# A change to a kernel

A Trainium2 kernel in raw Bass. Each change is traced through the code before it is run; then its result is given, and at the end why.

## The inputs

From the reference program:

~~~python
kernel_name = 'mk_gnn_preln_d4_gnn_r32_960b0e'
~~~

The reference program's inputs, by name, type and shape:

~~~text
x: float32 [3125, 64]
src: int32 [50000]
dst: int32 [50000]
edge_attr_32: float32 [50000, 32]
edge_type_16: int32 [50000]
edge_type_8: int32 [50000]
L0_gnn_weight: float32 [16, 64, 64]
L1_gnn_W_l: float32 [64, 64]
L1_gnn_b_l: float32 [64]
L1_gnn_W_r: float32 [64, 64]
L2_gnn_w1: float32 [160, 64]
L2_gnn_b1: float32 [64]
L2_gnn_w2: float32 [64, 64]
L2_gnn_b2: float32 [64]
L2_gnn_w3: float32 [128, 64]
L2_gnn_b3: float32 [64]
L2_gnn_w4: float32 [64, 64]
L2_gnn_b4: float32 [64]
L2_gnn_gamma: float32 [64]
L2_gnn_beta: float32 [64]
L3_gnn_rule_ids: int32 [4]
L3_gnn_W_r: float32 [8, 64, 64]
L3_gnn_Wq_w: float32 [64, 64]
L3_gnn_Wq_bias: float32 [64]
L3_gnn_Wk_w: float32 [192, 64]
L3_gnn_Wk_bias: float32 [64]
L3_gnn_rule_emb: float32 [32, 64]
L3_gnn_bias: float32 [64]
L3_gnn_ln_g: float32 [64]
L3_gnn_ln_b: float32 [64]
~~~

## The kernel

This version passes the check below. Parts that the changes do not touch are left out, as marked.

~~~python
import concourse.bass as bass
from concourse import mybir
from contextlib import ExitStack
P = 128
SG = 8
def network(nc, a, out, N, E):
    fp32, i32, bf16 = mybir.dt.float32, mybir.dt.int32, mybir.dt.bfloat16
    ALU, ACT = mybir.AluOpType, mybir.ActivationFunctionType
    AX = mybir.AxisListType.X
    PE_ = mybir.EngineType.PE
    SP_ = mybir.EngineType.SP
    DVE_, ACT_ = mybir.EngineType.DVE, mybir.EngineType.Activation
    D = a["x"].shape[1]
    ED = a["edge_attr_32"].shape[1]
    R0 = a["L0_gnn_weight"].shape[0]
    R3 = a["L3_gnn_W_r"].shape[0]
    NR = a["L3_gnn_rule_ids"].shape[0]
    TE = -(-E // P)
    TN = -(-N // P)
    SLOTS = -(-(TE + TN - 1) // (2 * SG)) * 2 * SG
    G = SLOTS // SG
    SC = -(-SLOTS // P)
    NT = TN + 1
    assert NT % 2 == 0 and SLOTS - (TE + TN - 1) <= 1 and G % 2 == 0
    M = NT // 2
    C = NT * D
# ... lines 27 to 30 left out
    with ctx:
# ... lines 32 to 41 left out
        table1_d = dram("table1", (NT * P, D))
        table2_d = dram("table2", (NT * P, D))
        table3_d = dram("table3", (NT * P, R3 * 2 * D))
# ... lines 45 to 47 left out
        W = D + 1
        PIECES = (16, 16, 12, 8)
        FIRST = [sum(PIECES[:c]) for c in range(len(PIECES))]
        START = [SG * f for f in FIRST]
        ROWS_OF = [SG * n for n in PIECES]
        flat = sb("flat", [P, SLOTS * D])
        values = flat[:, 0:2 * P * W].rearrange("p (s d) -> p s d", d=W)
        taken = [0]
        def early(rows_, shape, dt=fp32):
# ... lines 57 to 59 left out
            x = flat[0:rows_, taken[0]:taken[0] + n]
            taken[0] += n
            assert taken[0] <= SLOTS * (D - 3)
            if dt != fp32:
                x = x.bitcast(dt)
            if len(shape) == 1:
                return x
# ... lines 67 to 72 stand in the diff
        iota_slot = sb("iota_slot", [P, SC])
        iota_tile = sb("iota_tile", [P, SC])
        iota_p = sb("iota_p", [P, 1])
        iota_node = sb("iota_node", [P, NT])
        zeros = sb("zeros", [P, 512])
        fill_i = early(1, [2 * P], i32)
        zero_i = early(1, [P], i32)
# ... lines 80 to 90 left out
        wr3 = sb("wr3", [P, R3, D])
# ... lines 92 to 96 left out
        rule_ids = sb("rule_ids", [NR, 1], i32)
        rule_rows = sb("rule_rows", [NR, D])
# ... lines 99 to 101 left out
        rel_key = sb("rel_key", [P, R3, D])
        def row(name, t0=0, t1=NT):
# ... lines 104 to 117 left out
        tile_idx1 = early(P, [TE], i32)
        tile_idx3 = sb("tile_idx3", [P, TE], i32)
# ... lines 120 to 124 left out
        uvT = sb("uvT", [P, 3 * C])
# ... lines 126 to 139 left out
        TG = -(-TE // SG)
        TRING = PLACES // SG
# ... lines 142 to 145 left out
        oh = sb("oh", [P, 2, SG, P])
# ... lines 147 to 152 left out
        msg = sb("msg", [P, 2, SG, D])
# ... lines 154 to 163 left out
        ps = ctx.enter_context(nc.psum_tensor("ps", [P, 4096], fp32))
        acc = ps[:, 0:2048]
# ... lines 166 to 179 left out
        assert TN % CH == 0 and src_oh_at + BINS * BIN <= taken[0] and (2 * PICK + PICK) * P <= M * P
        src_oh = flat[:, src_oh_at:src_oh_at + BINS * BIN].bitcast(bf16).rearrange("p (q t k) -> p q t k", q=BINS, t=CH)
# ... lines 182 to 187 left out
        drop = sb("drop", [1, 1])
        drop_b = sb("drop_b", [P, 1])
        rescale = sb("rescale", [P, NT])
# ... lines 191 to 197 stand in the diff
        wqk = early(P, [2 * NR])
        bqk = early(P, [NR])
# ... lines 200 to 205 left out
        assert 8 < M <= 16 and M * P + 2 * NR * M <= 2048
        def pair(name):
            return paired[:, PAIRS.index(name), :]
# ... lines 209 to 211 left out
        assert all((SHIFT + PITCH * n) // 512 == (SHIFT + PITCH * n + W - 1) // 512 for n in range(NT)) and SHIFT + PITCH * NT <= 2048
        mixed = acc[:, SHIFT:SHIFT + PITCH * NT].rearrange("p (t d) -> p t d", d=PITCH)
        QR = D + NR
# ... lines 215 to 217 left out
        KEPT = (PIECES[LAST - 1] * SG) * W
        assert KEPT + WIDE - W + ROWS_OF[LAST] * WIDE <= 2 * P * W
        padded = flat[:, KEPT + WIDE - W:KEPT + WIDE - W + ROWS_OF[LAST] * WIDE]
# ... lines 221 to 232 left out
        def s(name):
            if name not in S:
                S[name] = sem(name)
            return S[name]
        for name in ("init", "const", "scratch", "x_in", "weights", "dst_in", "dve"):
            s(name)
        tile_gat = [s(f"tiles_gathered{b}") for b in range(TRING)]
# ... lines 240 to 244 left out
        assert G % RING == 0
# ... lines 246 to 252 left out
        def slot_places(engine, g):
            return loaded(engine, slot_row[0:1, g, 1, :], (PLACES - 1) * W)
        def slot_places3(engine, g):
            return loaded(engine, slot_row[0:1, g, 2, :], (PLACES - 1) * 2 * D)
        def tiles_in(k):
            return min(SG, TE - k * SG)
# ... lines 259 to 270 stand in the diff
            for g in range(G):
                step(g, g % RING, G - g)
        BIG, FAR = 1e38, 2.0 ** 20
        def chunk(eng, c, step):
            for lg in range(PIECES[c]):
                step(FIRST[c] + lg, lg, lg % RING, PIECES[c] - lg)
        def summed(c, lg, left):
# ... lines 278 to 281 left out
            if c == 2:
                once = PIECES[c] - RING
                return [FIRST[c - 1] + lg] if lg < once else [FIRST[c - 1] + once + 2 * (lg - once) + k for k in range(2)]
            return [FIRST[c - 1] + 2 * lg + k for k in range(2)] if 2 * lg < PIECES[c - 1] else []
        def half_of(c, lg, b, left, k):
            return b % 2 if c < 2 or (c == 2 and left > RING) else k
        assert PIECES == (16, 16, 12, 8) and sum(PIECES) == G and SC == 4 and RING == 4
# ... lines 289 to 293 left out
        for q in range(2):
            hf = slice(q * D, (q + 1) * D)
# ... lines 296 to 318 left out
        def _(sp):
# ... lines 320 to 327 left out
            for j, name in enumerate(("src", "edge_type_16", "edge_type_8")):
                sp.dma_start(tile_pack[:, j, 0:SC - 1, :], a[name][0:(SC - 1) * P * P].rearrange("(c p k) -> p c k", p=P, k=P)).then_inc(s("tiles_in"), 16)
                sp.dma_start(tile_pack[0:TE - 1 - (SC - 1) * P, j, SC - 1, :],
                             a[name][(SC - 1) * P * P:full].rearrange("(p k) -> p k", k=P)).then_inc(s("tiles_in"), 16)
                sp.dma_start(tile_pack[TE - 1 - (SC - 1) * P:TE - (SC - 1) * P, j, SC - 1, 0:ELAST], a[name][full:E].unsqueeze(0)).then_inc(s("tiles_in"), 16)
            dflat = dst_d.rearrange("t k -> (t k)")
            sp.dma_start(dflat[1:E + 1].rearrange("(p k) -> p k", k=E // 16), a["dst"].rearrange("(p k) -> p k", k=E // 16)).then_inc(s("scratch"), 16)
            for j, name in enumerate(("src", "dst", "edge_type_16", "edge_type_8")):
                sp.dma_start(pack_d[0:TE - 1, j * P:(j + 1) * P], a[name][0:full].rearrange("(t k) -> t k", k=P)).then_inc(s("scratch"), 16)
                sp.dma_start(pack_d[TE - 1:TE, j * P:j * P + ELAST], a[name][full:E].unsqueeze(0)).then_inc(s("scratch"), 16)
# ... lines 338 to 341 left out
            def table_out(l, n, b, table):
                sp.wait_ge(s("tabA"), NT * l + n + 1)
                sp.wait_ge(s("tabB"), NT * l + n + 1)
                sp.dma_start(table[bass.ds(n * P, P), :], stage[:, b, :]).then_inc(tab[b], 16)
# ... lines 346 to 353 left out
            sp.dma_start(ea_d[E:TE * P, :].rearrange("n d -> (n d)").unsqueeze(0), zeros[0:1, :].unsqueeze(1).broadcast_to([1, (TE * P - E) * ED // 512, 512])).then_inc(s("ea_scratch"), 16)
# ... lines 355 to 364 left out
            def plain_table(src_, table, signal, count):
                for k, (t0, t1) in enumerate(HALVES):
                    sp.wait_ge(s(signal), count + k)
                    sp.dma_start(table[t0 * P:t1 * P, :].rearrange("(t p) d -> p t d", p=P), part(src_, t0, t1)).then_inc(s("plain_table_out"), 16)
            def src_in(q, b):
                first = (q + 1) * 2 * SG + 2 * SG - PICK
                sp.dma_start(src_row[:, b], src_d[first:first + PICK, :].rearrange("t k -> (t k)").unsqueeze(0).broadcast_to([P, PICK * P])).then_inc(srcs[b], 16)
# ... lines 372 to 374 left out
            plain_table(h[:], table1_d, "h", 3)
# ... lines 376 to 378 left out
            plain_table(u, table2_d, "plain_table", 1)
# ... lines 380 to 382 left out
            def drow_in(k, g, b):
                sp.wait_ge(s("ohT"), k * G + g + 1)
                sp.dma_start(drow[:, b], drel_d[bass.ds(g * SG, SG), :].rearrange("t k -> (t k)").unsqueeze(0).broadcast_to([P, SG * P])
                             .rearrange("p (s k) -> p s k", s=SG)).then_inc(drows[b], 16)
            sp.wait_ge(s("ea_slot_out"), 16 * SC)
# ... lines 388 to 393 stand in the diff
            sp.wait_ge(s("x_done"), 1)
            sp.dma_start(out[0:HALVES[0][1] * P, :].rearrange("(t p) d -> p t d", p=P), part(xs, *HALVES[0])).then_inc(s("stored"), 16)
            sp.wait_ge(s("x_done"), 2)
# ... lines 397 to 400 left out
        def _(pool):
            nc.gpsimd.iota(iota_n[:], pattern=[[1, P]], base=0, channel_multiplier=0, allow_small_or_imprecise_dtypes=True).then_inc(s("const"), 1)
# ... lines 403 to 407 left out
            nc.gpsimd.memset(ident[:], 0.0).then_inc(s("ident0"), 1)
            pool.wait_ge(s("ident0"), 1)
            nc.gpsimd.affine_select(out=ident[:], in_=ident[:], compare_op=ALU.not_equal, fill=1.0, base=0,
# ... lines 411 to 413 left out
            pool.dma_start(dflat[0:1].unsqueeze(0), fill_i[0:1, 0:1]).then_inc(s("scratch_fill"), 16)
            pool.dma_start(dflat[E + 1:(TE + 1) * P].unsqueeze(0), fill_i[0:1, 0:(TE + 1) * P - E - 1]).then_inc(s("scratch_fill"), 16)
# ... lines 416 to 419 left out
            for c in range(SC):
                n = min(P, SLOTS - START[c])
                at_ = bass.IndirectOffsetOnAxis(ap=slot_ti[0:n, c:c + 1], axis=0)
# ... lines 423 to 433 stand in the diff
                if g >= TRING:
                    pool.wait_ge(s("used"), g - TRING + 3 + 3)
                gather_tiles(0, g, table0_d.rearrange("n (r d) -> (n r) d", d=D), lambda p: got0[:, p, 0:D], tile_idx0)
                if g in TAKE_EA:
# ... lines 438 to 441 left out
                    nc.gpsimd.indirect_dma_start(ea_rows[0:ROWS_OF[c], :], None, ea_d.rearrange("(t e) d -> t (e d)", e=P),
                                                 bass.IndirectOffsetOnAxis(ap=slot_ti[0:ROWS_OF[c], c:c + 1], axis=0)).then_inc(s("ea_taken"), 16)
            pool.wait_ge(s("weights"), NW)
            nc.gpsimd.indirect_dma_start(rule_rows[:], None, a["L3_gnn_rule_emb"][:, :],
                                         bass.IndirectOffsetOnAxis(ap=rule_ids[:, 0:1], axis=0)).then_inc(s("rule_rows"), 16)
            pool.wait_ge(s("plain_table_out"), 32)
            for g in range(TG):
                if g >= TRING:
                    pool.wait_ge(s("used"), G + g - TRING + 3 + 3)
                gather_tiles(1, g, table1_d[:, :], lambda p: got0[:, p, 0:D], tile_idx1)
            pool.wait_ge(s("plain_table_out"), 64)
            for g in range(TG):
# ... lines 454 to 462 stand in the diff
                    pool.wait_ge(s("qn"), 4)
                if k >= TRING:
                    pool.wait_ge(s("scored"), k - TRING + 3 + 3)
                    pool.wait_ge(s("values"), k - TRING + 3 + 1)
                gather_tiles(3, k, table3_d.rearrange("n (r d) -> (n r) d", d=2 * D), lambda p: got3[:, p, :], tile_idx3)
        @block.vector
        def _(dve):
            V = nc.vector
            chain = [0]
            def link(ins):
                chain[0] += 1
                ins.then_inc(s("dve"), 1)
                dve.wait_ge(s("dve"), chain[0])
# ... lines 476 to 482 left out
            def stage_free(eng, l, n):
                before = l * len(range(n % 4, NT, 4)) + n // 4
                if before:
                    eng.wait_ge(tab[n % 4], 16 * before)
            def table_half(n):
                dve.wait_ge(s("tab_ps"), 2 * n + 1)
                stage_free(dve, 0, n)
                V.tensor_copy(stage[:, n % 4, 0:512], acc[:, (n % 2) * 1024:(n % 2) * 1024 + 512]).then_inc(s("tabA"), 1)
            sums, squares = [0], [0]
            def centred(x, t0, t1):
                link(V.tensor_reduce(mean[:, t0:t1], part(x, t0, t1), AX, ALU.add))
                link(V.tensor_scalar(mean[:, t0:t1], mean[:, t0:t1], 1.0 / D, None, ALU.mult))
                V.tensor_tensor(part(v, t0, t1), part(x, t0, t1), mean[:, t0:t1].unsqueeze(2).broadcast_to([P, t1 - t0, D]), ALU.subtract).then_inc(s("centred"), 1)
            def deviation(between=None):
# ... lines 497 to 500 left out
                V.tensor_scalar(var[:], var[:], 1.0 / D, EPS, ALU.mult, ALU.add).then_inc(s("var"), 1)
# ... lines 502 to 508 left out
            def rectified():
                deviation()
                for t0, t1 in HALVES:
                    V.scalar_tensor_tensor(part(h, t0, t1), part(v, t0, t1), 0.0, each(std, t0, t1), ALU.max, ALU.mult).then_inc(s("h"), 1)
# ... lines 513 to 531 left out
            V.tensor_scalar(slot_n128[:], slot_n[:], float(P), None, ALU.mult).then_inc(s("slot_t"), 1)
# ... lines 533 to 537 left out
            dve.wait_ge(s("tiles_in"), 16 * 9)
# ... lines 539 to 568 left out
            def segment_bounds():
# ... lines 570 to 585 left out
                V.tensor_reduce(low_T[:], aux[0:2 * SC, 1024:1024 + P], AX, ALU.min).then_inc(s("bounds"), 1)
# ... lines 587 to 599 left out
            def onehots(g, b):
                for j in range(SG):
                    last = V.tensor_scalar(oh[:, b, j, :], iota_n[:], drel[:, bass.ds(g * SG + j, 1)], None, ALU.is_equal)
                last.then_inc(s("oh"), 1)
            def onehots_T(k, g, b):
                dve.wait_ge(drows[b], (k * G // 2 + 1) * 16 + (g - b) * 8)
                V.tensor_scalar(ohT[:, b], drow[:, b], iota_p[:, 0:1], None, ALU.is_equal).then_inc(s("ohT"), 1)
# ... lines 607 to 621 left out
            def picked(q, b):
                dve.wait_ge(s("src_used"), BINS + TN // CH * (q + 1))
                first = ((q + 1) * 2 * SG + 2 * SG - PICK) % PLACES
                V.tensor_reduce(got0[:, first:first + PICK, 0:D], picked_ps[b].rearrange("p k a d -> p k d a"), AX, ALU.add).then_inc(s("picked"), 1)
# ... lines 626 to 645 left out
            def blocks(name, ps_):
                for q in range(2):
                    hf = slice(q * D, (q + 1) * D)
# ... lines 649 to 654 left out
            V.tensor_reduce(rel_sum[:], wr3[:], AX, ALU.add).then_inc(s("rel_sum"), 1)
# ... lines 656 to 671 left out
            for q in range(2):
                hf = slice(q * D, (q + 1) * D)
# ... lines 674 to 681 left out
            for q in range(2):
                hf = slice(q * D, (q + 1) * D)
# ... lines 684 to 704 left out
            for t0, t1 in HALVES:
                V.tensor_tensor(part(u, t0, t1), part(tiles(acc), t0, t1), each(rcnt, t0, t1), ALU.mult).then_inc(s("u"), 1)
# ... lines 707 to 717 left out
            for k, (t0, t1) in enumerate(HALVES):
                dve.wait_ge(s("node_mm"), 5 + k)
                V.tensor_copy(part(u, t0, t1), part(tiles(acc), t0, t1)).then_inc(s("plain_table"), 1)
# ... lines 721 to 723 left out
            for k, (t0, t1) in enumerate(HALVES):
                dve.wait_ge(s("node_mm"), 9 + k)
                V.tensor_tensor(part(pre2, t0, t1), part(pre2, t0, t1), part(tiles(acc), t0, t1), ALU.add).then_inc(s("update_in"), 1)
# ... lines 727 to 735 left out
            def step2(g, b, left):
# ... lines 737 to 739 left out
                if g < TG:
                    tiles_landed(dve, 2, g)
                place = slot_places(DVE_, g)
                for j in range(SG):
                    last = V.tensor_tensor(msg[:, b % 2, j, :], eb[b % 2][:, j * D:(j + 1) * D], got[:, bass.ds(place[j], D)], ALU.add)
# ... lines 745 to 750 left out
            V.tensor_copy(part(u, t0, t1), part(tiles(acc), t0, t1)).then_inc(s("u"), 1)
            for k, (t0, t1) in enumerate(HALVES):
                dve.wait_ge(s("node_mm"), 13 + k)
                V.tensor_tensor(part(v, t0, t1), part(tiles(acc), t0, t1), part(pre2, t0, t1), ALU.add).then_inc(s("silu_in"), 1)
            for k, (t0, t1) in enumerate(HALVES):
                dve.wait_ge(s("node_mm"), 15 + k)
                V.tensor_tensor(part(v, t0, t1), part(tiles(acc), t0, t1), part(h, t0, t1), ALU.add).then_inc(s("centred"), 1)
            deviation(lambda: link(V.tensor_tensor(v, v, row("L2_gnn_gamma"), ALU.mult)))
            for t0, t1 in HALVES:
                link(V.tensor_tensor(part(v, t0, t1), part(v, t0, t1), each(std, t0, t1), ALU.mult))
# ... lines 761 to 766 stand in the diff
                V.tensor_tensor(stage[:, n % 4, :].rearrange("p (r q d) -> p r q d", q=2, d=D)[:, :, 1, :],
                                aux[:, n * D:(n + 1) * D].unsqueeze(1).broadcast_to([P, R3, D]), rel_key[:], ALU.add).then_inc(s("tabA"), 1)
            for k, (t0, t1) in enumerate(HALVES):
                dve.wait_ge(s("node_mm"), 19 + k)
                V.tensor_tensor(qn[:, t0:t1, 0:D], part(tiles(aux), t0, t1), row("L3_gnn_Wq_bias", t0, t1), ALU.add).then_inc(s("qn"), 1)
            V.tensor_tensor(qn[:, :, D:QR], aux[:, M * P:M * P + NT * NR].rearrange("p (t r) -> p t r", r=NR),
                            bqk.unsqueeze(1).broadcast_to([P, NT, NR]), ALU.add).then_inc(s("qn"), 1)
# ... lines 774 to 783 stand in the diff
                V.tensor_copy(rule_e[:, lg * SG:(lg + 1) * SG, :].rearrange(both_halves, q=2), qr_ps[g % 2][:, :, :, D:QR])
                for j in range(SG):
                    last = V.tensor_tensor(msg[:, 0, j, :], qr_ps[g % 2][:, j // 4, j % 4, 0:D], flat[:, bass.ds(place[j] + (RING3 + D), D)], ALU.mult)
                last.then_inc(s("prod"), 1)
                dve.wait_ge(s("prod"), g + 3)
                V.tensor_reduce(base[:, g * SG:(g + 1) * SG], msg[:, 0], AX, ALU.add).then_inc(s("scored"), 1)
            def weights_of(w, b):
                dve.wait_ge(s("used"), 3 * G + w + 1)
                for j in range(SG):
                    last = V.tensor_scalar(oh[:, b % 2, j, :], iota_n[:], drel[:, bass.ds(w * SG + j, 1)], base[:, bass.ds(w * SG + j, 1)], ALU.is_equal, ALU.mult)
                last.then_inc(s("oh"), 1)
            def last_weights_of(k):
                w = FIRST[LAST] + k
                dve.wait_ge(s("used"), 3 * G + (w + 1 if k < 2 else FIRST[LAST] + 2 if k < 4 else w - 1))
                for j in range(SG):
                    last = V.tensor_scalar((oh, ohT)[k % 4 // 2][:, k % 2, j, :], iota_n[:], drel[:, bass.ds(w * SG + j, 1)], base[:, bass.ds(w * SG + j, 1)], ALU.is_equal, ALU.mult)
                last.then_inc(s("oh"), 1)
            def step3(c):
                def step(g, lg, b, left):
                    if left > 1:
                        before3(g + 1, (b + 1) % 2)
# ... lines 805 to 810 stand in the diff
                dve.wait_ge(s("sm_ps"), 4 * c + 1)
                link(V.tensor_tensor(top[0:n], room[0][0:n, 0:P], valid[0:n, c, :], ALU.min))
                link(V.tensor_tensor_scan(fore[0:n], seg_start[0:n, c, :], top[0:n], -BIG, ALU.add, ALU.max))
# ... lines 814 to 831 left out
                V.tensor_tensor(prob[:, 0:n, :], rule_e[:, 0:n, :], scores.unsqueeze(2).broadcast_to([P, n, NR]), ALU.add)
                link(V.tensor_tensor(prob_m[:, 0:n, :], rule_e[:, 0:n, :], room[0][:, 0:n].unsqueeze(2).broadcast_to([P, n, NR]), ALU.add))
# ... lines 834 to 836 left out
                link(V.tensor_reduce(scores, prob[:, 0:n, :], AX, ALU.add))
                if c == LAST:
                    last_weights_of(0)
                if c:
                    dve.wait_ge(s("drop_ps"), c)
                    link(V.tensor_copy(drop_b[:], room[1][:, 0:1]))
                    link(V.scalar_tensor_tensor(rescale[:], held[:, 0, c - 1, :], drop_b[:, 0:1], held[:, 1, c - 1, :], ALU.mult, ALU.add))
                    dve.wait_ge(s("used"), 2 + 3 * G + FIRST[c])
                    link(V.tensor_tensor(mixed[:, :, 0:W], mixed[:, :, 0:W], rescale[:].unsqueeze(2).broadcast_to([P, NT, W]), ALU.mult))
                else:
                    link(V.memset(values[:, :, D:W], 1.0))
                dve.sem_inc(s("mixed"), 1)
            dve.sem_inc(s("scored"), 2)
# ... lines 850 to 855 stand in the diff
                last_weights_of(k)
            dve.wait_ge(s("used"), 2 + 4 * G)
            link(V.tensor_scalar(den[:], mixed[:, :, D], 1e-30, None, ALU.max))
            link(V.reciprocal(den[:], den[:]))
            for t0, t1 in HALVES:
                link(V.tensor_tensor(part(v, t0, t1), mixed[:, t0:t1, 0:D], each(den, t0, t1), ALU.mult))
                V.tensor_tensor(part(v, t0, t1), part(v, t0, t1), row("L3_gnn_bias", t0, t1), ALU.add).then_inc(s("centred"), 1)
            deviation(lambda: link(V.tensor_tensor(v, v, row("L3_gnn_ln_g"), ALU.mult)))
            for t0, t1 in HALVES:
                link(V.tensor_tensor(part(v, t0, t1), part(v, t0, t1), each(std, t0, t1), ALU.mult))
# ... lines 866 to 868 left out
        def _(act):
            A = nc.scalar
            roots, moved, squares = [0], [0], [0]
            def root():
                for t0, t1 in HALVES:
                    squares[0] += 1
                    act.wait_ge(s("centred"), squares[0])
                    A.activation(part(u, t0, t1), part(v, t0, t1), ACT.Square).then_inc(s("squared"), 1)
                roots[0] += 1
                act.wait_ge(s("var"), roots[0])
                A.activation(std[:], var[:], ACT.Sqrt).then_inc(s("std"), 1)
            def take_transposed(dest):
                for m in range(0, M, 4):
                    n = min(4, M - m)
                    act.wait_ge(s("T_ps"), moved[0] + 1)
                    A.copy(dest[:, m:m + n, :], tp[moved[0] % 2][:, 0:n * P].rearrange("p (m k) -> p m k", m=n)).then_inc(s("T_sb"), 1)
# ... lines 885 to 891 left out
            for n in range(NT):
# ... lines 893 to 896 left out
                if n >= EARLY:
                    act.wait_ge(s("tab_ps"), 2 * n + 1)
                    A.copy(stage[:, n % 4, 0:512], acc[:, at_:at_ + 512]).then_inc(s("tabA"), 1)
                act.wait_ge(s("tab_ps"), 2 * n + 2)
                A.copy(stage[:, n % 4, 512:1024], acc[:, at_ + 512:at_ + 1024]).then_inc(s("tabB"), 1)
# ... lines 902 to 921 left out
            for k, (t0, t1) in enumerate(HALVES):
                act.wait_ge(s("elu_in"), 1 + k)
                A.activation(part(v, t0, t1), part(v, t0, t1), ACT.Exp).then_inc(s("elu_exp"), 1)
            root()
            take_transposed(hT)
            def take_ea(g, b):
                act.wait_ge(s("eaT_ps"), g + 3)
                act.wait_ge(s("eb_ps"), g + 1)
                A.copy(eaT[:, b % 2], tp[b % 2][:, 0:2 * P].rearrange("p (q k) -> p q k", q=2)).then_inc(s("eaT_sb"), 1)
            def step2(g, b, left):
# ... lines 932 to 934 left out
                A.activation(msg[:, b % 2], msg[:, b % 2], ACT.Silu).then_inc(s("silu"), 1)
# ... lines 936 to 940 left out
            A.copy(part(u, t0, t1), part(tiles(acc), t0, t1)).then_inc(s("u_second"), 1)
            take_transposed(uT)
            for k, (t0, t1) in enumerate(HALVES):
                act.wait_ge(s("silu_in"), 1 + k)
                A.activation(part(u, t0, t1), part(v, t0, t1), ACT.Silu).then_inc(s("silu_out"), 1)
# ... lines 946 to 948 left out
            take_transposed(hT)
            for n in range(NT):
                act.wait_ge(s("tab_ps"), 2 * NT + n + 1)
# ... lines 952 to 962 stand in the diff
                        to = padded_rows[:, lg * SG:(lg + 1) * SG, 0:D]
                    else:
                        to = values[:, START[c] % (2 * P) + lg * SG:START[c] % (2 * P) + (lg + 1) * SG, 0:D]
# ... lines 966 to 971 stand in the diff
                if c == LAST:
                    act.wait_ge(s("used"), 2 + 3 * G + FIRST[LAST - 1])
                    A.copy(flat[:, KEPT:KEPT + WIDE - W], zeros[:, 0:WIDE - W])
# ... lines 975 to 980 stand in the diff
                    A.activation(drop[:], drop[:], ACT.Exp, scale=float(D) ** -0.5).then_inc(s("drop"), 1)
                A.activation(prob[:, 0:n, :], prob[:, 0:n, :], ACT.Exp, scale=float(D) ** -0.5).then_inc(s("exp_out"), 1)
            root()
        @block.tensor
        def _(pe):
# ... lines 986 to 995 left out
            for c in range(SC):
                last = T.matmul(aux[:, 1024 + c * P:1024 + (c + 1) * P], reach[:, c:c + 1].broadcast_to([P, P]), ident[:], start=True, stop=True)
            last.then_inc(s("reach_row"), 1)
            def node_transposes(src, *ready):
                for m in range(0, M, 4):
# ... lines 1001 to 1004 left out
                    for j in range(m, min(M, m + 4)):
                        last = T.transpose(tp[moved[0] % 2][:, (j - m) * P:(j - m + 1) * P], part(src, 2 * j, 2 * j + 2).rearrange("p t d -> p (t d)"), ident[:])
# ... lines 1007 to 1018 left out
            def table_ps(l, n):
                hf = slice((n % 2) * D, (n % 2) * D + D)
                lhs = hT[hf, n // 2, :]
                if l == 0:
                    at_ = (n % 2) * 1024
                    for r, freed in enumerate(("tabA", "tabB")):
                        if n >= 2:
                            pe.wait_ge(s(freed), n - 1)
                        T.matmul(acc[:, at_ + 512 * r:at_ + 512 * r + 512], lhs, w0[hf].rearrange("p r d -> p (r d)")[:, 512 * r:512 * r + 512], start=True, stop=True).then_inc(s("tab_ps"), 1)
                else:
                    if n >= 4:
                        pe.wait_ge(s("tabB"), NT + n - 3)
                    T.matmul(acc[:, (n % 4) * 512:(n % 4) * 512 + 512], lhs, wr3[hf].rearrange("p r d -> p (r d)"), start=True, stop=True).then_inc(s("tab_ps"), 1)
            def clear_sums():
                for c in range(4):
                    T.matmul(acc[:, 512 * c:512 * c + 512], zeros[:, 0:P], zeros[:], start=True, stop=True, skip_group_check=True)
# ... lines 1035 to 1050 left out
            def gathered_sums(l):
                pitch, shift, width = ((PITCH, SHIFT, W), (D, 0, D))[l]
                def step(g, b, left):
# ... lines 1054 to 1056 left out
                    place = slot_places(PE_, g)
                    pe.wait_ge(s("oh"), l * G + g + 1)
# ... lines 1059 to 1103 left out
            T.transpose(aux[0:2 * SC, 1024:1024 + P], lows[:], ident[:]).then_inc(s("bounds_ps"), 1)
            pe.wait_ge(s("bounds"), 2)
            T.matmul(aux[:, 1536:1536 + 2 * SC], low_T[:].broadcast_to([2 * SC, P]), ident[0:2 * SC, 0:2 * SC], start=True, stop=True).then_inc(s("bounds_ps"), 1)
# ... lines 1107 to 1124 left out
            T.matmul(aux[:, 1664:1664 + NR], wk3[:].rearrange("p q d -> p (q d)"), ruleT[:], start=True, stop=True).then_inc(s("prep_ps"), 1)
            pe.wait_ge(s("prep"), 2)
            T.matmul(aux[:, 1024:1024 + NR], wqT, key_rule[:], start=True, stop=True)
            T.matmul(aux[:, 1024 + NR:1024 + 2 * NR], bq_col.broadcast_to([D, P]), key_rule[0:D, :], start=True, stop=True).then_inc(s("prep_ps"), 1)
# ... lines 1129 to 1137 left out
            pe.wait_ge(s("plain_table"), 2)
# ... lines 1139 to 1158 left out
            def step2(g, b, left):
# ... lines 1160 to 1168 left out
                pe.wait_ge(s("oh"), 2 * G + g + 1)
                pe.wait_ge(s("silu"), g + 1)
                sum_into_nodes(b % 2, n, msg[:, b % 2])
# ... lines 1172 to 1176 left out
            node_products(acc, uT, pair("w23"))
            node_transposes(u, *both("silu_out", 1))
            node_products(acc, uT, pair("w4"))
            node_transposes(h[:], *both("h", 7))
            pe.wait_ge(s("T_sb"), moved[0])
            node_products(aux, hT, pair("wk1"))
            for n in range(NT):
                table_ps(1, n)
            pe.wait_ge(s("tabA"), 2 * NT)
# ... lines 1186 to 1191 stand in the diff
                for j in range(SG):
                    last = T.matmul(qr_ps[g % 2][:, j // 4, j % 4], ohT[:, b % 2, j, :], qn_room[:, bass.ds(n[j] * QR, P)], start=True, stop=True)
                last.then_inc(s("qr_ps"), 1)
            def weigh(w, lw, b, n=None):
                n = n or slot_tiles(PE_, w)
                pe.wait_ge(s("oh"), 3 * G + w + 1)
                pe.wait_ge(s("values"), w + 1)
                for j in range(SG):
                    last = T.matmul(acc[:, bass.ds(n[j] * PITCH + SHIFT, W)], oh[:, b % 2, j, :], values[:, bass.ds(lw * SG + j, 1), :].rearrange("p s d -> p (s d)"),
                                    start=False, stop=True, skip_group_check=True)
                last.then_inc(s("used"), 1)
            def step3(c):
                def step(g, lg, b, left):
# ... lines 1205 to 1210 stand in the diff
            def mix(c):
                n = ROWS_OF[c]
                pe.wait_ge(s("scored"), 2 + FIRST[c] + PIECES[c])
                T.transpose(room[0][0:n, 0:P], base[:, START[c]:START[c] + n], ident[:]).then_inc(s("sm_ps"), 1)
                pe.wait_ge(s("sm"), 3 * c + 1)
                T.transpose(room[1][0:1, 0:n], fore[0:n, P - 1:P], ident[0:n, 0:n])
                T.transpose(room[2][0:1, 0:n], back[0:n, 0:1], ident[0:n, 0:n]).then_inc(s("sm_ps"), 1)
                pe.wait_ge(s("sm"), 3 * c + 2)
                T.matmul(room[3][0:n, 0:1], carry_f[0:1, 0:n], ident[0:1, 0:1], start=True, stop=True)
                T.matmul(room[3][0:n, 1:2], carry_b[0:1, 1:n + 1], ident[0:1, 0:1], start=True, stop=True).then_inc(s("sm_ps"), 1)
                pe.wait_ge(s("sm"), 3 * c + 3)
                T.transpose(room[0][:, 0:n], top[0:n, :], ident[0:n, 0:n]).then_inc(s("sm_ps"), 1)
                if c:
# ... lines 1224 to 1232 stand in the diff
                w = FIRST[LAST] + k
                from_left = loaded(PE_, slot_aside[0:1, 0, k, :], ASIDE)
                at_ = loaded(PE_, slot_aside[0:1, 1, k, :], room_of(NT - 1))
                pe.wait_ge(s("oh"), 3 * G + w + 1)
                pe.wait_ge(s("values"), w + 1)
                for j in range(SG):
                    last = T.matmul(acc[:, bass.ds(at_[j], WIDE)], (oh, ohT)[k % 4 // 2][:, k % 2, j, :],
                                    flat[:, bass.ds(from_left[j] + (KEPT + WIDE - W - ASIDE + (k * SG + j) * WIDE), WIDE)],
                                    start=False, stop=True, skip_group_check=True)
# ... lines 1242 to 1257 left out
~~~

## The check

Each version is built for the chip and then run in the instruction-level simulator with its race detector on. The run must end, and the outputs must be finite and agree with the reference within bounds. A version can fail by a data race, a semaphore race, a deadlock, NaN or inf, wrong values, a read of memory that it has not written, or a refusal by the build. The simulator fills memory that was never written with NaN and refuses most reads of bytes that still belong to an earlier tile. The race detector takes semaphore waits and drains, with what follows from them, as order. Queue order serves between TensorE's matmuls and transposes, except in the row-tile case below; on another engine it does not order a compute instruction's write after an earlier compute instruction's read, whatever the distance. It also counts as data races, when nothing orders them, two engines on one PSUM bank and 32-partition quadrant, reads included; two matmuls from different row tiles of one tiling mode into one bank and quadrant; and two Pool instructions in which different Q7 cores both read or both write the same 16 partitions, the cores being counted from each operand's start partition. A wait on an engine's compute instruction covers its earlier compute instructions. Most reads of SBUF or PSUM bytes last written under another tensor's name are refused, padding included.

## Change 1, to the kernel above

~~~diff
--- before.py
+++ after.py
@@ -67,6 +67,7 @@
             names = "abcd"[:len(shape)]
             return x.rearrange(f"p ({' '.join(names)}) -> p {' '.join(names)}", **dict(zip(names, shape)))
         PLACES = 64
+        WHOLE = (0, 16)
         got = early(P, [PLACES * W])
         ident = sb("ident", [P, P])
         iota_n = sb("iota_n", [P, P])
@@ -191,7 +192,24 @@
         den = sb("den", [P, NT])
         prob = uvT[:, 0:P * NR].rearrange("p (s r) -> p s r", r=NR)
         prob_m = uvT[:, P * NR:2 * P * NR].rearrange("p (s r) -> p s r", r=NR)
+        assert WHOLE[1] <= PIECES[0] and 2 * WHOLE[1] <= 2 * P // R3 and 2 * P * NR + 2 * WHOLE[1] * D <= 2 * C
+        ahead3 = uvT[:, 2 * P * NR:2 * P * NR + 2 * WHOLE[1] * D].rearrange("p (t d) -> p t d", d=D)
+        oh_room = oh.rearrange("p b j k -> p (b j k)")
+        typeT = oh_room[:, 0:2 * P].rearrange("p (c k) -> p c k", c=2)
+        sides3 = oh_room[:, 256:256 + 2 * R3 * D].rearrange("p (q r d) -> p q r d", q=2, d=D)
+        type3_room = oh_room[:, 1280:1280 + 2 * P]
+        type3 = type3_room[:, 0:2 * WHOLE[1] * R3].rearrange("p (t r) -> p t r", r=R3)
+        aheadT3 = oh_room[:, 1536:1536 + 2 * P].rearrange("p (b k) -> p b k", b=2)
+        type3_i = oh_room[:, 1792:1792 + 2 * WHOLE[1]].bitcast(i32).rearrange("p (k q) -> p k q", q=2)
+        sel = oh_room[:, 1824:1832]
+        of_block = oh_room[:, 1832:1840]
+        of_eight = oh_room[:, 1840:1856]
+        rel_one = oh_room[:, 1856:1856 + D]
+        wk1_both = oh_room[:, 1920:1920 + D]
+        rel_rows = msg[:, 1]
+        assert R3 == SG and 2 * R3 * P == 2048
         RING3 = 2 * P * W
+        got3 = flat[:, RING3:RING3 + PLACES * 2 * D].rearrange("p (t d) -> p t d", d=2 * D)
         assert RING3 + PLACES * 2 * D <= SLOTS * (D - 3) and 2 * P * NR <= C
         PAIRS = ("wk1", "w1a", "w1b", "w3a", "wq", "wl", "wr", "w23", "w4", "centre")
         paired = early(P, [len(PAIRS), P])
@@ -259,12 +277,14 @@
         PICKS = 22
         def picks_of(k):
             return PICK if k % 2 and 1 <= k // 2 <= PICKS else 0
+        def ahead_of(l, k):
+            return 2 if l in (0, 3) and k < WHOLE[l // 3] else 0
+        def fetched(l, k):
+            return tiles_in(k) - ahead_of(l, k) - (picks_of(k) if l == 1 else 0)
         def tiles_landed(eng, l, k):
             b = k % TRING
-            def gathered_in(n, q):
-                return tiles_in(q) - (picks_of(q) if n == 1 else 0)
-            of_layers = sum(gathered_in(n, q) for n in range(l) for q in range(b, TG, TRING))
-            eng.wait_ge(tile_gat[b], 16 * (of_layers + sum(gathered_in(l, q) for q in range(b, k + 1, TRING))))
+            of_layers = sum(fetched(n, q) for n in range(l) for q in range(b, TG, TRING))
+            eng.wait_ge(tile_gat[b], 16 * (of_layers + sum(fetched(l, q) for q in range(b, k + 1, TRING))))
         EARLY = 6
         TAKE_EA = (12, 22, 32, 42)
         def groups(eng, step):
@@ -388,6 +408,7 @@
             for g in range(G):
                 drow_in(0, g, g % 2)
                 ea_in(g, g % 2)
+            plain_table(h[:], table1_d, "h", 7)
             tables_out(1, table3_d)
             for g in range(G):
                 drow_in(1, g, g % 2)
@@ -423,11 +444,16 @@
                 nc.gpsimd.indirect_dma_start(pack[0:n, c, :, :].rearrange("p a k -> p (a k)"), None, pack_d[:, :], at_).then_inc(s("packed"), 16)
                 nc.gpsimd.indirect_dma_start(dprev[0:n, c, :], None, dst_d[:, :], at_).then_inc(s("packed"), 16)
                 nc.gpsimd.indirect_dma_start(dnext[0:n, c, :], None, dst_d[:, :], at_, element_offset=2).then_inc(s("packed"), 16)
+            def gather_ahead(l, rows_):
+                for i in range(2 * WHOLE[l // 3]):
+                    t = i // 2 * SG + SG - 2 + i % 2
+                    nc.gpsimd.indirect_dma_start(rows_[:, i, :], None, table1_d[:, :],
+                                                 bass.IndirectOffsetOnAxis(ap=tile_idx1[:, t:t + 1], axis=0)).then_inc(s("ahead_in"), 16)
             pool.wait_ge(s("tables_made"), 1)
             for b in range(4):
                 pool.wait_ge(tab[b], 16 * len(range(b, NT, 4)))
             def gather_tiles(l, k, table, dest, idx):
-                for t in range(k * SG, k * SG + tiles_in(k) - (picks_of(k) if l == 1 else 0)):
+                for t in range(k * SG, k * SG + fetched(l, k)):
                     at_ = bass.IndirectOffsetOnAxis(ap=idx[:, t:t + 1], axis=0)
                     nc.gpsimd.indirect_dma_start(dest(t % PLACES), None, table, at_).then_inc(tile_gat[k % TRING], 16)
             for g in range(TG):
@@ -454,9 +480,10 @@
                 if g >= TRING:
                     pool.wait_ge(s("edge_sum"), g - TRING + 3 + 2)
                 gather_tiles(2, g, table2_d[:, :], lambda p: got0[:, p, 0:D], tile_idx1)
+            pool.wait_ge(s("plain_table_out"), 96)
+            gather_ahead(3, ahead3)
             for b in range(4):
                 pool.wait_ge(tab[b], 32 * len(range(b, NT, 4)))
-            got3 = flat[:, RING3:RING3 + PLACES * 2 * D].rearrange("p (t d) -> p t d", d=2 * D)
             for k in range(TG):
                 if k == 3:
                     pool.wait_ge(s("node_mm"), 20)
@@ -761,6 +788,20 @@
                 link(V.tensor_tensor(part(xs, t0, t1), part(xs, t0, t1), part(v, t0, t1), ALU.add))
                 centred(xs, t0, t1)
             rectified()
+            link(V.tensor_reduce(sel, ident.rearrange("p (i r) -> p r i", r=R3), AX, ALU.add))
+            link(V.tensor_reduce(of_eight, ident.rearrange("p (c r) -> p c r", r=R3), AX, ALU.add))
+            link(V.tensor_reduce(of_block, of_eight.rearrange("p (q v) -> p v q", q=2), AX, ALU.add))
+            link(V.tensor_tensor(sides3[:, 0], rel_key[:], sel.unsqueeze(2).broadcast_to([P, R3, D]), ALU.mult))
+            link(V.tensor_reduce(rel_one, sides3[:, 0].rearrange("p r d -> p d r"), AX, ALU.add))
+            link(V.tensor_tensor(rel_rows, rel_one.unsqueeze(1).broadcast_to([P, SG, D]), of_block.unsqueeze(2).broadcast_to([P, SG, D]), ALU.mult))
+            for q in range(2):
+                hf = slice(q * D, (q + 1) * D)
+                link(V.tensor_copy(wk1_both[hf], pair("wk1")[hf, hf]))
+            if 2 * WHOLE[1] * R3 < 2 * P:
+                link(V.memset(type3_room[:, 2 * WHOLE[1] * R3:], 0.0))
+            link(V.tensor_scalar(type3_i, tile_idx3[:, 0:SG * WHOLE[1]].rearrange("p (k j) -> p k j", j=SG)[:, :, SG - 2:SG], R3 - 1, None, ALU.bitwise_and))
+            V.tensor_tensor(type3, type3_i.rearrange("p k q -> p (k q)").unsqueeze(2).broadcast_to([P, 2 * WHOLE[1], R3]),
+                            iota_n[:, 0:R3].unsqueeze(1).broadcast_to([P, 2 * WHOLE[1], R3]), ALU.is_equal).then_inc(s("types"), 1)
             for n in range(NT):
                 dve.wait_ge(s("node_mm"), 17 + (n >= HALVES[1][0]))
                 stage_free(dve, 1, n)
@@ -774,10 +815,24 @@
             def before3(g, b):
                 dve.wait_ge(s("qr_ps"), g + 1)
                 onehots_T(1, g, b)
+            def of_type3(k):
+                place = (k * SG + SG - 2) % PLACES
+                dve.wait_ge(s("ahead_done"), 0 + k)
+                dve.wait_ge(s("ahead_mm"), 0 + k + 1)
+                for q in range(2):
+                    V.tensor_tensor(sides3[:, q], acc[:, 512 * q:512 * q + 512].rearrange("p (r d) -> p r d", d=D),
+                                    type3[:, 2 * k + q].unsqueeze(2).broadcast_to([P, R3, D]), ALU.mult).then_inc(s("ahead_read"), 1)
+                dve.wait_ge(s("ahead_read"), 0 + 2 * k + 2)
+                if k >= TRING:
+                    dve.wait_ge(s("scored"), k - TRING + 3 + 3)
+                    dve.wait_ge(s("values"), k - TRING + 3 + 1)
+                V.tensor_reduce(got3[:, place:place + 2, 0:D], sides3.rearrange("p q r d -> p q d r"), AX, ALU.add).then_inc(s("ahead_done"), 1)
             def score(g, lg, b):
                 place = slot_places3(DVE_, g)
                 if g < TG:
                     tiles_landed(dve, 3, g)
+                if g < WHOLE[1]:
+                    dve.wait_ge(s("ahead_keys"), g + 1)
                 dve.wait_ge(s("scored"), g + 2)
                 dve.wait_ge(s("qr_ps"), g + 3)
                 both_halves = "p (q s) d -> p q s d"
@@ -805,6 +860,8 @@
                     for k, w in enumerate(summed(c, lg, left)):
                         weights_of(w, half_of(c, lg, b, left, k))
                     score(g, lg, b)
+                    if g + 1 < WHOLE[1]:
+                        of_type3(g + 1)
                 return step
             def mix(c):
                 n = ROWS_OF[c]
@@ -850,6 +907,8 @@
             dve.sem_inc(s("prod"), 2)
             for c in range(SC):
                 before3(FIRST[c], 0)
+                if c == 0:
+                    of_type3(0)
                 chunk(dve, c, step3(c))
                 mix(c)
             for k in range(1, PIECES[LAST]):
@@ -952,11 +1011,24 @@
                 stage_free(1, n)
                 A.copy(stage[:, n % 4, :].rearrange("p (r q d) -> p r q d", q=2, d=D)[:, :, 0, :],
                        acc[:, (n % 4) * 512:(n % 4) * 512 + 512].rearrange("p (r d) -> p r d", d=D)).then_inc(s("tabB"), 1)
+            def turned3(k):
+                act.wait_ge(s("ahead_T"), 0 + k + 1)
+                if k >= 2:
+                    act.wait_ge(s("ahead_mm"), 0 + k - 1)
+                A.copy(aheadT3[:, k % 2], acc[:, 1536:1536 + P]).then_inc(s("ahead_sb"), 1)
+            def keys3(k):
+                place = (k * SG + SG - 2) % PLACES
+                act.wait_ge(s("ahead_mm"), 0 + k + 1)
+                if k >= TRING:
+                    act.wait_ge(s("scored"), k - TRING + 3 + 3)
+                A.copy(got3[:, place:place + 2, D:2 * D], acc[:, 1024:1024 + 2 * D].rearrange("p (q d) -> p q d", q=2)).then_inc(s("ahead_keys"), 1)
             def step3(c):
                 def step(g, lg, b, left):
                     place = slot_places3(ACT_, g)
                     if g < TG:
                         tiles_landed(act, 3, g)
+                    if g < WHOLE[1]:
+                        act.wait_ge(s("ahead_done"), 0 + g + 1)
                     if c == 2:
                         act.wait_ge(s("used"), 3 * G + g - 2 * PIECES[0] + 3)
                     if c == LAST:
@@ -966,6 +1038,10 @@
                     for j in range(SG):
                         last = A.copy(to[:, j, :], flat[:, bass.ds(place[j] + RING3, D)])
                     last.then_inc(s("values"), 1)
+                    if g + 1 < WHOLE[1]:
+                        keys3(g + 1)
+                    if g + 2 < WHOLE[1]:
+                        turned3(g + 2)
                 return step
             for c in range(SC):
                 n = ROWS_OF[c]
@@ -975,6 +1051,12 @@
                     for lg in range(PIECES[LAST]):
                         A.copy(padded_rows[:, lg * SG:(lg + 1) * SG, W:WIDE], zeros[:, 0:SG * (WIDE - W)].rearrange("p (s d) -> p s d", s=SG))
                     A.activation(padded_rows[:, :, D:W], zeros[:, 0:ROWS_OF[LAST]].unsqueeze(2), ACT.Copy, bias=1.0).then_inc(s("padding"), 1)
+                if c == 0:
+                    act.wait_ge(s("typeT_ps"), 1)
+                    A.copy(typeT, acc[:, 1536:1536 + 2 * P].rearrange("p (c k) -> p c k", c=2)).then_inc(s("typeT_sb"), 1)
+                    turned3(0)
+                    keys3(0)
+                    turned3(1)
                 chunk(act, c, step3(c))
                 act.wait_ge(s("exp_in"), c + 1)
                 if c:
@@ -1186,6 +1268,27 @@
             node_products(aux, hT, pair("wq"), more=wqk)
             pe.wait_ge(s("tabB"), 2 * NT)
             pe.wait_ge(s("qn"), 4)
+            pe.wait_ge(s("types"), 1)
+            for c in range(2):
+                last = T.transpose(acc[:, 1536 + c * P:1536 + (c + 1) * P], type3_room[:, c * P:(c + 1) * P], ident[:])
+            last.then_inc(s("typeT_ps"), 1)
+            def turned3(k):
+                T.transpose(acc[:, 1536:1536 + P], ahead3[:, 2 * k:2 * k + 2, :].rearrange("p t d -> p (t d)"), ident[:]).then_inc(s("ahead_T"), 1)
+            def typed3(k):
+                pe.wait_ge(s("ahead_sb"), 0 + k + 1)
+                if k:
+                    pe.wait_ge(s("ahead_read"), 0 + 2 * k)
+                    pe.wait_ge(s("ahead_keys"), k)
+                for q in range(2):
+                    hf = slice(q * D, (q + 1) * D)
+                    T.matmul(acc[:, 512 * q:512 * q + 512], aheadT3[hf, k % 2, :], wr3[hf].rearrange("p r d -> p (r d)"), start=True, stop=True)
+                for q in range(2):
+                    hf = slice(q * D, (q + 1) * D)
+                    c, v_ = (2 * k + q) // 16, (2 * k + q) % 16
+                    rel = slice(v_ // 8 * D, (v_ // 8 + 1) * D)
+                    T.matmul(acc[:, 1024 + q * D:1024 + (q + 1) * D], aheadT3[hf, k % 2, :], wk1_both[hf], start=True, stop=False, skip_group_check=True)
+                    last = T.matmul(acc[:, 1024 + q * D:1024 + (q + 1) * D], typeT[rel, c, :], rel_rows[rel, v_ % 8, :], start=False, stop=True, skip_group_check=True)
+                last.then_inc(s("ahead_mm"), 1)
             def query(g, b, n):
                 pe.wait_ge(s("ohT"), G + g + 3)
                 pe.wait_ge(s("prod"), g + 1)
@@ -1205,6 +1308,10 @@
                     n = slot_tiles(PE_, g)
                     earlier = [(w, slot_tiles(PE_, w)) for w in summed(c, lg, left)]
                     query(g, b, n)
+                    if g + 1 < WHOLE[1]:
+                        typed3(g + 1)
+                    if g + 2 < WHOLE[1]:
+                        turned3(g + 2)
                     for k, (w, n_w) in enumerate(earlier):
                         weigh(w, w if c < 3 else w - 2 * PIECES[0], half_of(c, lg, b, left, k), n_w)
                 return step
@@ -1224,9 +1331,17 @@
                     pe.wait_ge(s("drop"), c)
                     T.matmul(room[1][:, 0:1], drop[:].broadcast_to([1, P]), ident[0:1, 0:1], start=True, stop=True).then_inc(s("drop_ps"), 1)
                 pe.wait_ge(s("mixed"), c + 1)
-            clear_sums()
+            pe.wait_ge(s("typeT_sb"), 1)
+            pe.wait_ge(s("ahead_in"), 16 * 32)
+            turned3(0)
+            typed3(0)
+            turned3(1)
             for c in range(SC):
                 chunk(pe, c, step3(c))
+                if c == 0:
+                    pe.wait_ge(s("ahead_read"), 32)
+                    pe.wait_ge(s("ahead_keys"), WHOLE[1])
+                    clear_sums()
                 mix(c)
             pe.wait_ge(s("padding"), 1)
             for k in range(PIECES[LAST]):
~~~

### Trace

1. The hunks, in order.
- `WHOLE = (0, 16)`.
- New views: `ahead3` in `uvT`; `typeT`, `sides3`, `type3`, `aheadT3`, `type3_i`, `sel`, `of_block`, `of_eight`, `rel_one`, `wk1_both` in `oh`; `rel_rows = msg[:, 1]`; `got3` moved up.
- `ahead_of`, `fetched`: layer 3 gathers two tiles fewer in groups 0 to 15; `tile_gat` counts follow.
- SP: `plain_table(h[:], table1_d, "h", 7)`, adding 32 to `plain_table_out`.
- Pool: `gather_ahead` (32 DMAs, `ahead_in`), `gather_tiles` uses `fetched`, a wait on 96.
- DVE: set-up block ending in `types`; `of_type3` (banks 0 and 1, `ahead_read`, `ahead_done`); `ahead_keys` wait in `score`.
- ACT: `turned3` (bank 3), `keys3` (bank 2), the `typeT` copy.
- PE: two transposes into bank 3, `turned3`, `typed3`; `clear_sums()` moved behind chunk 0.

2. Layout in `oh_room`, 2·8·128 = 2048 columns. `R3 == SG` gives 8; `wr3[hf]` against a 512-column bank gives D = 64. `typeT` 0:256, `sides3` 256:1280, `type3` 1280:1536, `aheadT3` 1536:1792, `type3_i` 1792:1824, `sel` to 1832, `of_block` to 1840, `of_eight` to 1856, `rel_one` to 1920, `wk1_both` to 1984. No overlap. `ahead3` is 2048:4096 of `uvT`; PIECES sums to G = 52, SLOTS = 416, and with NR at most 8 or so the assert on 2·C depends on NR. All are views of existing tensors, so the names stay.

3. Gather counts. `ahead_of(0, k)` is 0 since `WHOLE[0]` is 0. For l = 3, k = 0: `fetched` = 8 − 2 = 6, tiles 0 to 5; places 6 and 7 come from `of_type3(0)` and `keys3(0)`. k = 15: place (120 + 6) % 64 = 62. Both `gather_tiles` and `tiles_landed` use `fetched`, so the waits match the increments.

4. `plain_table_out`: 32 and 64 earlier, two more DMAs of 16 give 96; Pool waits for 96 and then issues 32 DMAs, 512 on `ahead_in`, which PE awaits as `16 * 32`. Is the overwrite of `table1_d` ordered after the layer-1 gathers? It follows `h` ≥ 7, produced by DVE after layer 2, and DVE or PE waited on those gathers through `tiles_landed`; the chain holds. Does `ahead3` hit live data? With C = NT·64 and 8 < M ≤ 16, columns 2048:4096 lie over `v` or `uT`-like parts of `uvT`; the split is on lines left out. A view read by `rectified()` (`v`) is finished once `h` reaches 8, which the second DMA awaits.

5. Counters of the pipeline. `ahead_mm` reaches k + 1 after `typed3(k)`. `of_type3(k)` adds 2 to `ahead_read` and 1 to `ahead_done`. `typed3(k)` waits `ahead_read` ≥ 2k and `ahead_keys` ≥ k, so banks 0 to 2 are free. After k = 15: `ahead_read` 32, `ahead_keys` 16, as awaited before `clear_sums()`.

6. Bank 3. PE `turned3(0)` follows `typeT_sb`. PE `turned3(k+1)` follows `typed3(k)`, which waited `ahead_sb` ≥ k + 1, the ACT copy of round k. ACT `turned3(k)` waits `ahead_T` ≥ k + 1, and for k ≥ 2 `ahead_mm` ≥ k − 1, which frees half k % 2 of `aheadT3`. The last copy, k = 15, precedes `typed3(15)` and so `clear_sums()`. Ordered.

7. Deadlock? Order at g = 0: PE `query(0)`, `typed3(1)` needs `ahead_sb` 2, `ahead_read` 2, `ahead_keys` 1. ACT gives `turned3(1)` and `keys3(0)` in its prologue; DVE gives `of_type3(0)` before the chunk. ACT step 0 needs `ahead_done` 1, then `keys3(1)` needs `ahead_mm` 2. DVE step g runs `before3(g+1)` with `qr_ps` ≥ g + 2, met by `query(g−1)` given the offset of 2, then `score(g)` needs `query(g)` and `keys3(g)`. PE `query(g)` comes after `typed3(g)`, needing `of_type3(g−1)`, done at the end of DVE step g − 2. For k = 8 (TRING = 8): `scored` ≥ 6 means `score(3)`, `values` ≥ 4; both long past. No cycle appears.

8. Reuse of `oh` by `weights_of` in chunk 1: it follows DVE `mix(0)`, which waits `sm_ps` from PE after `typed3(15)`; DVE's own reduce on `sides3` precedes `link` waits. `msg[:, 1]` is untouched by `score`, which uses `msg[:, 0]`. Closed by those waits.

9. Row tiles in `typed3`. The first loop: q = 0 uses `aheadT3[0:64]` into bank 0, q = 1 uses `aheadT3[64:128]` into bank 1: different row tiles, different banks, allowed. The second loop writes `acc[:, 1024 + q * D : ...]`, columns 1024:1088 and 1088:1152, both in bank 2 (1024:1536), all 128 partitions, so all four quadrants. Each matmul contracts over 64 partitions. The Trainium skill, TensorE: Matmul & The Clock Gate, states that the row tile follows the start partition of the operands.
 k = 0: q = 0, `hf` 0:64, v_ = 0, `rel` 0:64; both on row 0. q = 1, `hf` 64:128 (row 64), v_ = 1, `rel` 0:64 (row 0). The sequence into bank 2 is rows 0, 0, 64, 0.
 k = 4: v_ = 8, 9, `rel` 64:128; rows 0, 64, 64, 64.
 k = 15: c = 1, v_ = 14, 15; rows 0, 64, 64, 64.
 Is anything between them? Only `last.then_inc(s("ahead_mm"), 1)` at the end; no wait or drain stands inside the loop. The Trainium skill, PSUM — Partial Sum Buffer, states that different row tiles may not access one bank at the same time and that software must order them. All four are 64-row by 128-column matmuls, one tiling mode. The second and third matmul of the loop at k = 0 therefore write bank 2, same quadrants, from rows 0 and 64 with queue order only, which the check does not accept across row tiles. This is a data race on every schedule.

10. Written-bits in bank 2: q = 1 `start=True` clears the bank's bits after the q = 0 group has been issued in full; data stay, so in program order the values are right.

11. The DVE set-up block. `bitwise_and` with int32 in and out and an integer constant: whether the builder takes that immediate is not printed. `is_equal` of int32 `type3_i` with `iota_n` converts to fp32, values 0 to 7, exact. Inputs start at the same partitions. The first writes into `oh` and `msg[:, 1]` follow the `node_mm` waits of layer 2, which cover PE's earlier reads; `msg` was read by DVE's successors PE and ACT, covered through `silu`. The memset branch is skipped, 256 < 256 being false. `rectified()` ends without a link, but the new block touches neither `h` nor `v`.

12. Two engines on PSUM: `of_type3` reads banks 0 and 1 on DVE while `keys3` reads bank 2 on ACT, and `qr_ps` sits on lines left out, presumably outside `acc`; not decided here.

13. Weighing. The counts, layout and waits close. The certain fault is step 9: `typed3(0)` runs in PE's prologue, before chunk 0, and issues unordered matmuls from row tiles 0 and 64 into bank 2. A build refusal over the integer immediate or an assert is possible but shown by no printed line. The forecast is a data race at the first `typed3`.

Verdict before the run: it fails with a data race (chance of passing: 12 in 100).

### Result

The version failed with a data race.

~~~text
PsumBankConflict: PSUM bank conflict (core 0): PE WRITE(ps) and the earlier PE WRITE(ps) both use PSUM bank 2, partitions 0-31, and nothing orders them: the earlier instruction is PE instruction #4465 and engine PE is only synchronized with PE instructions through #4461. PSUM collision: two Tensor Engine matmuls from different row tiles (stationary operands at SBUF partitions 0 and 64, tiling mode 64x128) write the same PSUM bank quadrant (partitions 0-127 and 0-127) without ordering. The PE array runs different row tiles of one tiling mode concurrently; on trn2 this is NRT error 1004 (PSUM_COLLISION) at 4 or more fp32 columns per matmul and silently wrong sums at 1-2 columns.
Prior Instruction I-45837 :  PE Matmult out=[dt.float32@ps_set+1024:[[4096, 128], [1, 64]]] in=[dt.float32@msg_set+512:[[1024, 64], [1, 64]], dt.float32@oh_set:[[2048, 64], [1, 128]]] start_tensor_calc=False stop_tensor_calc=True tile_size=(64, 128) tile_position=(0, 0) 
Current Instruction I-45838 :  PE Matmult out=[dt.float32@ps_set+1088:[[4096, 128], [1, 64]]] in=[dt.float32@oh_set+132992:[[2048, 64], [1, 64]], dt.float32@oh_set+132608:[[2048, 64], [1, 128]]] start_tensor_calc=True stop_tensor_calc=False tile_size=(64, 128) tile_position=(64, 0) 
  Fi
~~~

## Trying a fix

Step 9 found it: I-45837 reads `rel_rows` and `typeT` at row tile 0, I-45838 `aheadT3` and `wk1_both` at row tile 64, both writing bank 2. The repair tried here puts completion waits inside `typed3`'s second loop, within each `q` pair as well as between pairs.

~~~diff
--- before.py
+++ after.py
@@ -1287,6 +1287,10 @@
                     c, v_ = (2 * k + q) // 16, (2 * k + q) % 16
                     rel = slice(v_ // 8 * D, (v_ // 8 + 1) * D)
-                    T.matmul(acc[:, 1024 + q * D:1024 + (q + 1) * D], aheadT3[hf, k % 2, :], wk1_both[hf], start=True, stop=False, skip_group_check=True)
+                    T.matmul(acc[:, 1024 + q * D:1024 + (q + 1) * D], aheadT3[hf, k % 2, :], wk1_both[hf], start=True, stop=False, skip_group_check=True).then_inc(s("ahead_row"), 1)
+                    pe.wait_ge(s("ahead_row"), 3 * k + 2 * q + 1)
                     last = T.matmul(acc[:, 1024 + q * D:1024 + (q + 1) * D], typeT[rel, c, :], rel_rows[rel, v_ % 8, :], start=False, stop=True, skip_group_check=True)
+                    if q == 0:
+                        last.then_inc(s("ahead_row"), 1)
+                        pe.wait_ge(s("ahead_row"), 3 * k + 2)
                 last.then_inc(s("ahead_mm"), 1)
             def query(g, b, n):
~~~

Each bank 2 matmul now completes before the next is issued. The counts are 3k + 1, 3k + 2 and 3k + 3, and all increments come from PE itself, so no cycle arises; the last matmul still raises `ahead_mm`. One semaphore is added. The first fault stopped the run early in layer 3, so a hidden fault remains possible, most likely over reused parts of `uvT` or `flat` whose users are on left-out lines. Chance of passing: 73 in 100.

The patched version passed the check.

The run confirms that with completion waits inside the second loop of `typed3` the version passes and no second fault shows; the patched version was not run on a chip. It cures the race but orders more than needed: 24 of the 48 new waits separate row tiles. For `v_` below 8, 3k + 1 parts two row 0 matmuls; for `v_` from 8, only 3k + 1 is needed. The overlap allowed between the other matmuls is given up.

## Why change 1 failed

The rule comes from the Trainium skill, PSUM — Partial Sum Buffer: different row tiles of one tiling mode need software ordering to share a bank quadrant.

Before the change, the half-height matmuls of `table_ps` into `acc` were already kept apart by banks: in `table_ps(1, n)` an even `n` uses row tile 0 and banks 0 and 2, and an odd `n` uses row tile 64 and banks 1 and 3. Its wait on `tabB` is for the copy out of the bank. `clear_sums()` and `weigh` contract over all 128 partitions.

A chip would be harmed: that page measured error 1004 at 4 or more fp32 columns per matmul, and these write 64 (not run on a chip).

The trace in hindsight. Step 9 decided it, by listing the row tiles in issue order.

Step 7 holds in "done at the end of DVE step g − 2" for g ≥ 2, since step g calls `of_type3(g + 1)`; for g = 1 there is no such step, and `of_type3(0)` runs before the chunk.

Step 2 guessed "NR at most 8 or so", and its "2048:4096" for `ahead3`, repeated in step 4, is false: that start needs NR = 8, but the assert `M * P + 2 * NR * M <= 2048` holds M to 15, so C is at most 1920, and `2 * P * NR <= C` then holds NR to 7; steps 4, 11 and 12 rested on left-out lines. The run reached `typed3(0)`, so the build accepted the asserts and the integer `bitwise_and` immediate. The patched version keeps that immediate.

To carry over. When a change adds matmuls whose operands cover only part of the partitions, such as `[hf]` or `[rel]`, list each one's start partition and output bank in issue order. Two row tiles of one tiling mode writing the same bank and quadrant need a wait or a drain between them, separate banks or quadrants, operands moved to one row tile, or one full-height matmul.
